# A change to a kernel

A Trainium2 kernel in raw Bass. Each change is traced through the code before it is run; then its result is given, and at the end why.

## The inputs

The reference program's inputs, by name, type and shape:

~~~text
L0_attn_hidden_states: float32 [4, 512, 128]
L0_attn_Wq: float32 [128, 128]
L0_attn_bq: float32 [128]
L0_attn_Wqa: float32 [128, 16]
L0_attn_bqa: float32 [16]
L0_attn_Wk: float32 [128, 128]
L0_attn_bk: float32 [128]
L0_attn_Wka: float32 [128, 16]
L0_attn_bka: float32 [16]
L0_attn_Wt: float32 [128, 128]
L0_attn_bt: float32 [128]
L0_ffn_w_gate: float32 [352, 128]
L0_ffn_w_up: float32 [352, 128]
L0_ffn_w_down: float32 [128, 352]
L0_c: float32 [4, 128]
L0_wmod: float32 [128, 768]
L1_attn_W_in: float32 [2, 512, 128]
L1_attn_conv_w: float32 [2, 256, 4]
L1_attn_conv_b: float32 [2, 256]
L1_attn_W_x: float32 [2, 40, 256]
L1_attn_W_dt: float32 [2, 256, 8]
L1_attn_b_dt: float32 [2, 256]
L1_attn_A_log: float32 [2, 256, 16]
L1_attn_D: float32 [2, 256]
L1_attn_W_out: float32 [2, 128, 256]
L1_ffn_router_w: float32 [8, 128]
L1_ffn_w1: float32 [8, 128, 512]
L1_ffn_b1: float32 [8, 512]
L1_ffn_w2: float32 [8, 512, 128]
L1_ffn_b2: float32 [8, 128]
L1_c: float32 [4, 128]
L1_wmod: float32 [128, 768]
~~~

## The kernel

This version passes the check below. Parts that the changes do not touch are left out, as marked.

~~~python
from contextlib import ExitStack
import numpy as np
import concourse.bass as bass
from concourse import mybir
ALU = mybir.AluOpType
ACT = mybir.ActivationFunctionType
AX = mybir.AxisListType.X
F32 = mybir.dt.float32
BF16 = mybir.dt.bfloat16
U32 = mybir.dt.uint32
P = 128
B, S, D = 4, 512, 128
TB = S // P
NT = B * TB
T = B * S
H = 16
DH = D // H
SCALE = 1.0 / DH ** 0.5
LN_EPS = 1e-5
GATE_MIN = 0.25
FF = 352
QB = 16
QMAX = 6.0
ROUND = 2.0 ** 22
ROUND_LOW = 2.0 ** 22 + 1.0
TIE_DOWN = 1.0 - 2.0 ** -24
L = 2
DI = 2 * D
IC = DI // P
NS = 16
KC = 4
DR = 8
E = 8
HID = 512
HC = HID // P
CAP = max(1, int(S * 2.0 / E) + 1)
V_CT = 0
V_BQ = V_CT + 2 * B
V_BK = V_BQ + 1
V_BQA = V_BK + 1
V_BKA = V_BQA + 1
V_CW = V_BKA + 1
V_CB = V_CW + L * IC * KC
V_BDT = V_CB + L * IC
V_AL = V_BDT + L * IC
V_DV = V_AL + L * IC * NS
NV = V_DV + L * IC
def turns(engine, count):
    yield 0
    with engine.Fori(1, count) as i:
        yield i
def after(engine, semaphore, value):
    if not isinstance(value, int) or value > 0:
        engine.wait_ge(semaphore, value)
class Chain:
    def __init__(self, engine, sem):
        self.engine, self.sem, self.count = engine, sem, 0
    def mark(self, ins):
        ins.then_inc(self.sem, 1)
        self.count += 1
        return self.count
    def need(self, value):
        self.engine.wait_ge(self.sem, value)
    def link(self, ins):
        self.need(self.mark(ins))
def adaln_kernel(nc, x_in, vecs_in, bt_in, b2_in, w_mod_in, w_attn_in, w_ffn_in, w_in_in, w_x_in, w_dt_in,
                 w_out_in, w_router_in, b1_in, w1_in, w2_in, out):
    with ExitStack() as ctx:
        def sb(name, shape, dt=F32):
            return ctx.enter_context(nc.sbuf_tensor(name, shape, dt))
        def sem(name):
            return ctx.enter_context(nc.semaphore(name))
        ps = ctx.enter_context(nc.psum_tensor("ps", [P, 8, 512], F32))
        ident = sb("ident", [P, P])
        ones = sb("ones", [P, P])
        vecs = sb("vecs", [P, NV])
        eps = sb("eps", [P, 1])
        bt_row = sb("bt_row", [1, D])
        w_mod = sb("w_mod", [P, 2, 6 * D])
        w_attn = sb("w_attn", [P, 5, D])
        x_tok = sb("x_tok", [P, NT, D])
        xn = sb("xn", [P, NT, D])
        hT = sb("hT", [P, T])
        silu_c = sb("silu_c", [P, 2 * B])
        mod_cols = sb("mod_cols", [P, 6, B])
        gates = sb("gates", [P, 4, B, D])
        shift_b = sb("shift_b", [P, B, D])
        scale_b = sb("scale_b", [P, B, D])
        stats = sb("stats", [P, NT, 6])
        mv = sb("mv", [P, NT, 2])
        std = sb("std", [P, NT])
        rstd = sb("rstd", [P, NT])
        nmr = sb("nmr", [P, NT])
        tmpA = sb("tmpA", [P, 4096])
        tmpB = sb("tmpB", [P, 4096])
        gate_abs = tmpA[:, 0:4 * B * D].rearrange("p (g b d) -> p g b d", g=4, b=B)
        gate_sign = tmpA[:, 4 * B * D:8 * B * D].rearrange("p (g b d) -> p g b d", g=4, b=B)
        mqT, mkT = tmpA[:, 0:T], tmpA[:, T:2 * T]
        soft = tmpB[:, 0:T].rearrange("p (b s) -> p b s", b=B)
        weighted = tmpB[:, T:T + 512]
        wk_pooled = tmpB[:, T + 512:T + 1024].rearrange("p (b d) -> p b d", b=B)
        wt_pooled = tmpB[:, T + 1024:T + 1536].rearrange("p (b d) -> p b d", b=B)
        bt_gate = sb("bt_gate", [1, B, D])
        sc4 = sb("sc4", [P, 16, B])
        NQW = 6 * D + FF
        w_ffn = sb("w_ffn", [P, NQW])
        q_mag = sb("q_mag", [P, NQW])
        q_amax = sb("q_amax", [P, NQW // QB])
        q_scale = sb("q_scale", [P, 3, NQW // QB])
        q_inv = sb("q_inv", [P, 3, NQW // QB])
        big = sb("big", [P, 2 * IC * T])
        wgT = big[:, 0:2 * FF].rearrange("p (i f) -> p i f", i=2)
        wdT = big[:, 2 * FF:2 * FF + 3 * D].rearrange("p (k d) -> p k d", k=3)
        wd_gated = big[:, 2048:2048 + 3 * B * D].rearrange("p (b k d) -> p b k d", b=B, k=3)
        x4 = big[:, 4096:4096 + 2 * TB * D].rearrange("p (k t d) -> p k t d", k=2, t=TB)
        xqT = big[:, 5120:5120 + 2 * S].rearrange("p (k s) -> p k s", k=2)
        mag_x = big[:, 6144:6144 + TB * D]
        mag_h = big[:, 6656:6656 + 4 * FF].rearrange("p (k f) -> p k f", k=2)
        silu_g = tmpA[:, 0:4 * FF].rearrange("p (h t f) -> p h t f", h=2, t=2)
        hid = tmpB[:, 0:4 * FF].rearrange("p (h t f) -> p h t f", h=2, t=2)
        hqT = tmpB[:, 4 * FF:4 * FF + 12 * P].rearrange("p (h t k n) -> p h t k n", h=2, t=2, k=3)
        KD = [P, P, FF - 2 * P]
        def x_flat(b):
            return x4[:, b % 2, :, :].rearrange("p t d -> p (t d)")
        def hid_flat(pair):
            return hid[:, pair % 2, :, :].rearrange("p t f -> p (t f)")
        w_in = sb("w_in", [P, L, 2 * DI])
        w_x = sb("w_x", [P, L, IC, DR + 2 * NS])
        w_dt = sb("w_dt", [DR, L, DI])
        w_out = sb("w_out", [P, L, IC, D])
        a_neg = sb("a_neg", [P, L, IC, NS])
        uT = tmpA[:].rearrange("p (b i s) -> p b i s", b=B, i=IC)
        zT = tmpB[:].rearrange("p (b i s) -> p b i s", b=B, i=IC)
        dtT = big[:, 0:IC * T].rearrange("p (b i s) -> p b i s", b=B, i=IC)
        dtuT = big[:, IC * T:2 * IC * T].rearrange("p (b i s) -> p b i s", b=B, i=IC)
        SP = S + KC - 1
        XD, DTP = [4, 5], 6
        hs_all = sb("hs_all", [P, 2 * IC * S])
        hs = hs_all[:].rearrange("p (k i s) -> p k i s", k=2, i=IC)
        hc_all = sb("hc_all", [P, 4 * IC * S])
        bc_parts = sb("bc_parts", [96, B, S], BF16)
        bc_mid = hs_all[0:2 * NS, 0:S].bitcast(BF16).rearrange("p (k s) -> p k s", k=2)
        bc_rest = hs_all[0:2 * NS, S:3 * S].rearrange("p (k s) -> p k s", k=2)
        dt_low = hs_all[0:DR, 3 * S:4 * S]
        splus = dtuT
        da = sb("da", [P, 2, IC, S])
        u_pad = hc_all[:, 0:2 * IC * SP].rearrange("p (b i s) -> p b i s", b=2, i=IC)
        hc = hc_all[:].rearrange("p (k i s) -> p k i s", k=4, i=IC)
        row_sel = sb("row_sel", [96, 2 * NS, P], BF16)
        dbu = sb("dbu", [P, 2, IC, S])
        c_row = sb("c_row", [P, 4, S])
        conv = c_row[:].rearrange("p (b i) s -> p b i s", b=2)
        y_sb = sb("y_sb", [P, IC, S])
        h1T = xn[:].rearrange("p t d -> p (t d)")
        DT_AT = [4, 8, 12]
        LAG = 3
        SHARE = [3, 6, 9, 12, 15]
        NORMAL = [n for n in range(NS) if n not in SHARE]
        ROWS_AHEAD, INC_AHEAD, OUT_AT, Y_AT = 3, 3, 5, 2
        DA_BUF = {n: i % 2 for i, n in enumerate(NORMAL)}
        HS_BUF = [n % 3 for n in range(NS - 1)] + [1]
        b_row = w_mod[:, :, 0:S]
        diag_d = shift_b
        hs3 = [hs_all[:, 0:IC * S], hs_all[:, IC * S:2 * IC * S], w_ffn[:, 0:IC * S]]
        YS, DBU, DAP, BB, CB, OUT = 0, 2, 4, 6, 7, 6
        def shares(n):
            return sum(m < n for m in SHARE)
        def normals(n):
            return n - shares(n)
        def rows_before(n):
            return n + sum(m < n + ROWS_AHEAD for m in SHARE)
        ROWS = NS + len(SHARE)
        def since(buf, n):
            return next(d for d in range(1, NS + 1) if buf.get((n - d) % NS) == buf[n])
        HS_SINCE = [since(dict(enumerate(HS_BUF)), n) for n in range(NS)]
        DA_SINCE = {n: since(DA_BUF, n) for n in NORMAL} | {n: since({m: 0 for m in SHARE}, n) for n in SHARE}
        MULT_SINCE = {n: since({m: 0 for m in NORMAL}, n) for n in NORMAL}
        INC_SINCE = {n: since({m: i % 2 for i, m in enumerate(SHARE)}, n) for n in SHARE}
        BE = B * E
        SLOTS = CAP - 1
        w_router = sb("w_router", [P, E])
        w1 = tmpA[:].rearrange("p (e h) -> p e h", e=E)
        w2 = tmpB[:].rearrange("p (e c d) -> p e c d", e=E, c=HC)
        b1 = sb("b1", [P, E * HC])
        s_tok = w_attn[:, 0, :].rearrange("p (t e) -> p t e", t=NT)
        s_perm = w_attn[:, 1, :].rearrange("p (t b e) -> p t b e", t=TB, b=B)
        s_red = sb("s_red", [P, 2, NT])
        s_be = dbu[0:BE, 0, 0, :]
        s_left = dbu[0:BE, 0, 1, :]
        top8 = sb("top8", [BE, 8])
        top_at = sb("top_at", [BE, 8], U32)
        last_at = sb("last_at", [BE, 1])
        token_no = dbu[0:BE, 1, 0, :]
        chosen = dbu[0:BE, 1, 1, :]
        slot_be = hs_all[0:BE, 0:S]
        slot_rows = hs_all[0:BE, S:S + S // 2].bitcast(BF16)
        gate_rest = hs_all[0:BE, 2 * S:3 * S]
        gate_mid = hs_all[0:BE, 3 * S:3 * S + S // 2].bitcast(BF16)
        gate_parts = bc_parts[:, 0, :]
        end_w = hc_all[0:2 * BE, 0:S]
        end_rhs = q_mag[0:2 * BE, 0:B * D].rearrange("p (b d) -> p b d", b=B)
        own_batch = sb("own_batch", [BE, B])
        slot_tok = w_attn[:, 2, :].rearrange("p (t n) -> p t n", t=TB)
        last_tok = w_attn[:, 3, :].rearrange("p (t n) -> p t n", t=TB)
        slot_no = sb("slot_no", [P, P])
        slot_of = sb("slot_of", [P, 1])
        pick = big[:, 0:2 * TB * P].rearrange("p (k t n) -> p k t n", k=2, t=TB)
        place = big[:, 1024:1024 + 2 * S].rearrange("p (k s) -> p k s", k=2)
        xn_b = big[:, 2048:2048 + TB * D].rearrange("p (t d) -> p t d", t=TB)
        xg = big[:, 2560:2560 + 2 * P].rearrange("p (k n) -> p k n", k=2)
        gelu = big[:, 3072:3072 + HC * P].rearrange("p (c n) -> p c n", c=HC)
        y_slots = big[:, 3584:3584 + 2 * D].rearrange("p (k d) -> p k d", k=2)
        xl = big[:, 4096:4096 + BE].rearrange("p (b e) -> p b e", b=B)
        hl = big[:, 4128:4128 + BE * HC].rearrange("p (f b) -> p f b", b=B)
        yl = big[:, 4256:4256 + BE].rearrange("p (b e) -> p b e", b=B)
        gated_sum = big[:, 4608:4608 + S].rearrange("p (t d) -> p t d", t=TB)
        gate_rows = big[:, 5632:5632 + S]
        mod_b = sb("mod_b", [P, 2])
        ACC, SLOT, GATE, XG, HH, YY, XL, HL = range(8)
        ld_vec, ld_mod, ld_x, ld_attn, ld_bt = sem("ld_vec"), sem("ld_mod"), sem("ld_x"), sem("ld_attn"), sem("ld_bt")
        consts = sem("consts")
        c_ready = sem("c_ready")
        mod_mm = sem("mod_mm")
        mod_raw = sem("mod_raw")
        mod_abs = sem("mod_abs")
        mod_done = sem("mod_done")
        stat_ready, std_ready, xn_ready = sem("stat_ready"), sem("std_ready"), sem("xn_ready")
        norm_tr, hT_ready = sem("norm_tr"), sem("hT_ready")
        a_mq, a_mqT, a_mk, a_mkT = (sem(n) for n in ("a_mq", "a_mqT", "a_mk", "a_mkT"))
        a_score, a_bias, a_exp_s, a_pooled = (sem(n) for n in ("a_score", "a_bias", "a_exp_s", "a_pooled"))
        a_out, a_x = sem("a_out"), sem("a_x")
        ld_ffn = sem("ld_ffn")
        nmr_ready = sem("nmr_ready")
        q_x, q_h = ({n: sem(f"{n}_{of}") for n in ("q_scale", "q_divided", "q_mag", "q_rounded", "q_done")}
                    for of in ("x", "h"))
        f_wtr, f_wT, f_wd, f_xn, f_h = (sem(n) for n in ("f_wtr", "f_wT", "f_wd", "f_xn", "f_h"))
        f_tr, f_xqT, f_gu, f_silu, f_hid = (sem(n) for n in ("f_tr", "f_xqT", "f_gu", "f_silu", "f_hid"))
        f_htr, f_hqT, f_down, f_x = (sem(n) for n in ("f_htr", "f_hqT", "f_down", "f_x"))
        ld_mamba = sem("ld_mamba")
        a_exp, a_ready = sem("a_exp"), sem("a_ready")
        LN = ["m_in", "m_u0", "m_z", "m_conv", "m_u", "m_xd", "m_dtl", "m_hi", "m_r1", "m_mid", "m_lo", "m_dtp",
              "m_abs", "m_pos", "m_ln", "m_dt", "m_dtu"]
        sems = [{n: sem(f"{n}_{l}") for n in LN} for l in range(L)]
        c_bb, c_cb, c_bs, c_inc, c_da, c_cs, c_bm, c_scan, c_hc, c_sum, c_y, c_out, c_h = (sem(n) for n in (
            "c_bb", "c_cb", "c_bs", "c_inc", "c_da", "c_cs", "c_bm", "c_scan", "c_hc", "c_sum", "c_y", "c_out", "c_h"))
        pad_ready, decay_zero, diag_ready = sem("pad_ready"), sem("decay_zero"), sem("diag_ready")
        m_back, m_x = sem("m_back"), sem("m_x")
        ld_moe = sem("ld_moe")
        ld_w = sem("ld_w")
        e_rt, e_sh, e_exp, e_s, e_str = (sem(n) for n in ("e_rt", "e_sh", "e_exp", "e_s", "e_str"))
        e_slot, e_slot_tr, e_slot_tok, e_gate, e_hi, e_rest, e_mid, e_lo, e_end = (sem(n) for n in (
            "e_slot", "e_slot_tr", "e_slot_tok", "e_gate", "e_hi", "e_rest", "e_mid", "e_lo", "e_end"))
        last_pe, last_act, l_b1, l_yT, l_end = (sem(n) for n in ("last_pe", "last_act", "l_b1", "l_yT", "l_end"))
        e_gate_rows = sem("e_gate_rows")
        e_batch, e_pick, e_gather, e_xg, e_rows, e_place, e_h, e_g, e_y, e_ye, e_scatter, e_sum, e_drain, e_x = (
            sem(n) for n in ("e_batch", "e_pick", "e_gather", "e_xg", "e_rows", "e_place", "e_h", "e_g", "e_y", "e_ye",
                             "e_scatter", "e_sum", "e_drain", "e_x"))
        dve_chain, pool_chain = sem("dve_chain"), sem("pool_chain")
        stored = sem("stored")
        block = ctx.enter_context(nc.Block())
        def vec(col, n=1):
            return vecs[:, col:col + n]
        @block.sync
        def _(sp):
            sp.dma_start(vecs[:], vecs_in).then_inc(ld_vec, 16)
            sp.dma_start(w_mod[:], w_mod_in).then_inc(ld_mod, 16)
            sp.dma_start(x_tok[:], x_in).then_inc(ld_x, 16)
            sp.dma_start(w_attn[:], w_attn_in).then_inc(ld_attn, 16)
            sp.dma_start(bt_row[:], bt_in).then_inc(ld_bt, 16)
            sp.dma_start(w_ffn[:], w_ffn_in).then_inc(ld_ffn, 16)
            for dst, src in ((w_in, w_in_in), (w_x, w_x_in), (w_dt, w_dt_in), (w_out, w_out_in)):
                sp.dma_start(dst[:], src).then_inc(ld_mamba, 16)
            sp.wait_ge(f_wtr, 1)
            for dst, src in ((w_router[:], w_router_in), (b1[:], b1_in), (end_rhs[0:BE], b2_in)):
                sp.dma_start(dst, src).then_inc(ld_moe, 16)
            sp.wait_ge(c_y, L * B)
            for half in range(2):
                es = slice(half * E // 2, (half + 1) * E // 2)
                sp.dma_start(w1[:, es, :], w1_in[:, es, :]).then_inc(ld_w, 16)
                sp.dma_start(w2[:, es, :, :], w2_in[:, es, :, :]).then_inc(ld_w, 16)
            for b in range(B):
                sp.wait_ge(e_x, b + 1)
                sp.dma_start(out[:, b * TB:(b + 1) * TB, :], x_tok[:, b * TB:(b + 1) * TB, :]).then_inc(stored, 16)
            sp.wait_ge(stored, 16 * B)
        @block.gpsimd
        def _(pool):
            chain = Chain(pool, pool_chain)
            nc.gpsimd.memset(ones[:], 1.0).then_inc(consts, 1)
            nc.gpsimd.memset(eps[:], LN_EPS).then_inc(consts, 1)
            pool.wait_ge(consts, 2)
            nc.gpsimd.affine_select(out=ident[:], in_=ones[:], compare_op=ALU.is_equal, fill=0.0, base=0,
                                    pattern=[[-1, P]], channel_multiplier=1).then_inc(consts, 1)
            nc.gpsimd.iota(slot_no[:], pattern=[[1, P]], base=1, channel_multiplier=0, allow_small_or_imprecise_dtypes=True)
            nc.gpsimd.iota(slot_of[:], pattern=[[0, 1]], base=1, channel_multiplier=1, allow_small_or_imprecise_dtypes=True)
            nc.gpsimd.memset(row_sel[:], 0.0).then_inc(consts, 1)
            for part in range(3):
                pool.wait_ge(consts, 4 + part)
                nc.gpsimd.affine_select(out=row_sel[:], in_=row_sel[:], compare_op=ALU.not_equal, fill=1.0,
                                        base=-2 * NS * part, pattern=[[-1, 2 * NS], [0, P]],
                                        channel_multiplier=1).then_inc(consts, 1)
            def blocks(ap):
                return ap.rearrange("p (n q) -> p n q", q=QB)
            def divide(q, k, buf, slot):
                n = buf.shape[1] // QB
                pool.wait_ge(q["q_scale"], k + 1)
                nc.gpsimd.tensor_tensor(blocks(buf), blocks(buf), q_inv[:, slot, 0:n].unsqueeze(2).to_broadcast([P, n, QB]),
                                        ALU.mult).then_inc(q["q_divided"], 1)
            def rescale(q, k, buf, mag, slot):
                n = buf.shape[1] // QB
                pool.wait_ge(q["q_rounded"], k + 1)
                nc.gpsimd.tensor_tensor(blocks(buf), blocks(mag), q_scale[:, slot, 0:n].unsqueeze(2).to_broadcast([P, n, QB]),
                                        ALU.mult).then_inc(q["q_done"], 1)
            def modulate_x(b):
                pool.wait_ge(f_xn, b + 1)
                chain.link(nc.gpsimd.tensor_tensor(x4[:, b % 2, :, :], x4[:, b % 2, :, :],
                                                   scale_b[:, b, :].unsqueeze(1).to_broadcast([P, TB, D]), ALU.mult))
                nc.gpsimd.tensor_tensor(x4[:, b % 2, :, :], x4[:, b % 2, :, :],
                                        shift_b[:, b, :].unsqueeze(1).to_broadcast([P, TB, D]), ALU.add).then_inc(f_h, 1)
# ... lines 319 to 345 left out
            for l in range(L):
                q = sems[l]
                def dt_times_u(b):
                    pool.wait_ge(q["m_dt"], b + 1)
                    nc.gpsimd.tensor_tensor(dtuT[:, b, :, :], dtT[:, b, :, :], uT[:, b, :, :], ALU.mult).then_inc(q["m_dtu"], 1)
                dt_times_u(0)
                def rows_ready(b, n):
                    pool.wait_ge(c_bs, len(SHARE) * (l * B + b) + shares(n) + 1)
                    pool.wait_ge(q["m_dtu"], b + 1)
                    after(pool, c_scan, NS * (l * B + b) + n - INC_SINCE[n] + 1)
                def increments(b, n):
                    k = shares(n) % 2
                    nc.gpsimd.tensor_tensor(dbu[:, k, :, :], dtuT[:, b, :, :],
                                            b_row[:, k, :].unsqueeze(1).to_broadcast([P, IC, S]),
                                            ALU.mult).then_inc(c_inc, 1)
                for b in turns(pool, B):
                    for n in range(NS):
                        at = NS * (l * B + b) + n
                        if n + INC_AHEAD in SHARE:
                            rows_ready(b, n + INC_AHEAD)
                        pool.wait_ge(c_cs, at + 1)
                        after(pool, c_sum, at - 3)
                        pool.wait_ge(c_scan, at + 1)
                        nc.gpsimd.tensor_tensor(hc[:, n % 4, :, :], hs3[HS_BUF[n]].rearrange("p (i s) -> p i s", i=IC),
                                                c_row[:, n % 4, :].unsqueeze(1).to_broadcast([P, IC, S]),
                                                ALU.mult).then_inc(c_hc, 1)
                        if n + INC_AHEAD in SHARE:
                            increments(b, n + INC_AHEAD)
                        if isinstance(b, int) and n in DT_AT:
# ... lines 375 to 383 left out
        def _(act):
# ... lines 385 to 391 left out
            def magnitudes(q, k, buf, mag):
                act.wait_ge(q["q_divided"], k + 1)
                nc.scalar.activation(mag, buf, ACT.Abs, scale=ROUND).then_inc(q["q_mag"], 1)
# ... lines 395 to 419 left out
            def normalise_x(b):
                act.wait_ge(nmr_ready, 1)
                after(act, f_tr, b - 1)
                for j in range(TB):
                    t = b * TB + j
                    ins = nc.scalar.activation(x4[:, b % 2, j, :], x_tok[:, t, :], ACT.Identity, bias=nmr[:, t:t + 1],
                                               scale=rstd[:, t:t + 1])
                ins.then_inc(f_xn, 1)
            def evacuate_x(b):
                act.wait_ge(f_tr, b + 1)
                after(act, f_gu, 2 * (b - 1))
                nc.scalar.copy(xqT[:, b % 2, :], ps[:, 0, :]).then_inc(f_xqT, 1)
            def evacuate_hidden(pair):
                act.wait_ge(f_htr, pair + 1)
                after(act, f_down, pair - 1)
                src = ps[:, 5:7, 0:3 * P].rearrange("p t (k n) -> p t k n", k=3)
                nc.scalar.copy(hqT[:, pair % 2, :, 0:2, :], src[:, :, 0:2, :])
                nc.scalar.copy(hqT[0:KD[2], pair % 2, :, 2, :], src[0:KD[2], :, 2, :]).then_inc(f_hqT, 1)
# ... lines 438 to 465 left out
            for l in range(L):
# ... lines 467 to 510 left out
                def softplus_log(b):
                    act.wait_ge(q["m_abs"], b + 1)
                    nc.scalar.activation(splus[:, b, :, :], splus[:, b, :, :], ACT.Exp, scale=-1.0).then_inc(q["m_ln"], 1)
                    act.wait_ge(q["m_ln"], 2 * b + 1)
                    nc.scalar.activation(splus[:, b, :, :], splus[:, b, :, :], ACT.Ln, bias=1.0).then_inc(q["m_ln"], 1)
# ... lines 516 to 518 left out
                def store_h(b):
                    act.wait_ge(c_out, l * B + b)
                    cols = slice((b - 1) * S, b * S) if isinstance(b, int) else bass.ds((b - 1) * S, S)
                    nc.scalar.copy(h1T[:, cols], ps[:, OUT, :]).then_inc(c_h, 1)
                for b in turns(act, B):
                    for n in range(NS):
# ... lines 525 to 529 left out
                        act.wait_ge(c_cb, ROWS * (l * B + b) + rows_before(n) + 1)
                        nc.scalar.copy(c_row[:, n % 4, :], ps[:, CB, :]).then_inc(c_cs, 1)
                        for i in range(IC):
                            decay = ps[:, DAP + i, 1:S] if n in SHARE else da[:, DA_BUF[n], i, 1:S]
                            ins = nc.scalar.activation(decay, dtT[:, b, i, 1:S], ACT.Exp, scale=a_neg[:, l, i, n:n + 1])
                        ins.then_inc(c_da, 1)
                        if n + ROWS_AHEAD in SHARE:
                            m = n + ROWS_AHEAD
                            act.wait_ge(c_cb, ROWS * (l * B + b) + rows_before(n) + 2)
                            after(act, c_scan, at + ROWS_AHEAD - INC_SINCE[m] + 1)
                            nc.scalar.copy(b_row[:, shares(m) % 2, :], ps[:, CB, :]).then_inc(c_bs, 1)
                        if n == OUT_AT + 1 and not isinstance(b, int):
                            store_h(b)
                        if isinstance(b, int) and n + 2 in DT_AT:
# ... lines 544 to 566 left out
            def expert_gelu(at, e):
                act.wait_ge(e_h, at + 1)
                after(act, e_y, at)
                for c in range(HC):
                    ins = nc.scalar.activation(gelu[:, c, :], ps[:, HH, c * P:(c + 1) * P], ACT.Gelu,
                                               bias=b1[:, e * HC + c:e * HC + c + 1])
                ins.then_inc(e_g, 1)
            def slot_outputs(at, e):
                act.wait_ge(e_y, at + 1)
                after(act, e_scatter, at - 1)
                nc.scalar.copy(y_slots[:, e % 2, :], ps[:, YY, 0:D]).then_inc(e_ye, 1)
# ... lines 578 to 599 left out
        def _(pe):
# ... lines 601 to 616 left out
            def project(bank, sem_, lhsT, rhs):
                nc.tensor.matmul(ps[:, bank, :], lhsT, rhs, start=True, stop=True).then_inc(sem_, 1)
# ... lines 619 to 626 left out
            pe.wait_ge(ld_attn, 16)
            for b in range(B):
                pe.wait_ge(hT_ready, b + 1)
                project(4 + b, a_mq, w_attn[:, 0, :], hT[:, b * S:(b + 1) * S])
            for b in range(B):
                project(b, a_mk, w_attn[:, 2, :], hT[:, b * S:(b + 1) * S])
            for b in range(B):
                pe.wait_ge(a_mqT, b + 1)
                project(4 + b, a_score, w_attn[:, 1, :], mqT[:, b * S:(b + 1) * S])
            for b in range(B):
                pe.wait_ge(a_pooled, b + 1)
                pe.wait_ge(a_mkT, b + 1)
                pe.wait_ge(a_exp_s, b + 1)
                project(4 + b, a_score, wk_pooled[:, b, :], mkT[:, b * S:(b + 1) * S])
            for b in range(B):
                pe.wait_ge(a_pooled, B + b + 1)
                for j in range(TB):
                    nc.tensor.matmul(ps[:, b, j * P:(j + 1) * P], mqT[:, (b * TB + j) * P:(b * TB + j + 1) * P],
                                     wt_pooled[:, b, :], start=True, stop=False)
                    mm = nc.tensor.matmul(ps[:, b, j * P:(j + 1) * P], ones[0:1, :], bt_gate[:, b, :],
                                          start=False, stop=True)
                mm.then_inc(a_out, 1)
            pe.wait_ge(q_x["q_done"], 1)
            pe.wait_ge(a_x, B)
            for i in range(2):
                for k, n in enumerate(KD):
                    nc.tensor.transpose(ps[:, i, k * P:k * P + n], w_ffn[0:n, (3 * i + k) * D:(3 * i + k + 1) * D],
                                        ident[0:n, 0:n])
            for k, n in enumerate(KD):
                mm = nc.tensor.transpose(ps[0:n, 2, k * P:(k + 1) * P], w_ffn[:, 6 * D + k * P:6 * D + k * P + n], ident[:])
            mm.then_inc(f_wtr, 1)
            def transpose_x(b):
                pe.wait_ge(q_x["q_done"], b + 2)
                after(pe, f_xqT, b)
                pe.wait_ge(f_wT, 3)
                for j in range(TB):
                    mm = nc.tensor.transpose(ps[:, 0, j * P:(j + 1) * P], x4[:, b % 2, j, :], ident[:])
                mm.then_inc(f_tr, 1)
            def gate_and_up(pair):
                b, h = divmod(pair, 2)
                pe.wait_ge(f_xqT, b + 1)
                after(pe, f_silu, pair)
                after(pe, f_hid, pair)
                for i in range(2):
                    for j in range(2):
                        mm = nc.tensor.matmul(ps[:, 1 + 2 * i + j, 0:FF], xqT[:, b % 2, (2 * h + j) * P:(2 * h + j + 1) * P],
                                              wgT[:, i, :], start=True, stop=True)
                mm.then_inc(f_gu, 1)
            def transpose_hidden(pair):
                pe.wait_ge(q_h["q_done"], pair + 1)
                after(pe, f_hqT, pair)
                for j in range(2):
                    for k, n in enumerate(KD):
                        mm = nc.tensor.transpose(ps[0:n, 5 + j, k * P:(k + 1) * P], hid[:, pair % 2, j, k * P:k * P + n],
                                                 ident[:])
                mm.then_inc(f_htr, 1)
            def down(pair):
                pe.wait_ge(f_hqT, pair + 1)
                pe.wait_ge(f_wd, B)
                after(pe, f_x, pair)
                for j in range(2):
                    for k, n in enumerate(KD):
                        mm = nc.tensor.matmul(ps[:, 7, j * P:(j + 1) * P], hqT[0:n, pair % 2, j, k, :],
                                              wd_gated[0:n, pair // 2, k, :], start=(k == 0), stop=(k == 2))
                mm.then_inc(f_down, 1)
            transpose_x(0)
            gate_and_up(0)
            for pair in range(2 * B):
                if pair + 1 < 2 * B:
                    gate_and_up(pair + 1)
                if pair >= 2:
                    down(pair - 2)
                if pair:
                    transpose_hidden(pair - 1)
                if pair % 2 == 0 and pair // 2 + 1 < B:
                    transpose_x(pair // 2 + 1)
            down(2 * B - 2)
            transpose_hidden(2 * B - 1)
            down(2 * B - 1)
            for b in range(B):
                pe.wait_ge(xn_ready, NT + TB * (b + 1))
                pe.wait_ge(f_x, 2 * B)
                for j in range(TB):
                    mm = nc.tensor.transpose(ps[:, b, j * P:(j + 1) * P], xn[:, b * TB + j, :], ident[:])
                mm.then_inc(norm_tr, 1)
            pe.wait_ge(ld_mamba, 64)
            pe.wait_ge(hT_ready, 2 * B)
            pe.wait_ge(consts, 7)
            for l in range(L):
                q = sems[l]
                src = [hT, h1T][l]
                def project_in(b, half):
                    if l:
                        pe.wait_ge(c_h, b + 1)
                    after(pe, q[["m_u0", "m_z"][half]], [2, 1][half] * b)
                    for i in range(IC):
                        mm = nc.tensor.matmul(ps[:, 2 * half + i, :], w_in[:, l, (2 * half + i) * P:(2 * half + i + 1) * P],
                                              src[:, b * S:(b + 1) * S], start=True, stop=True)
                    mm.then_inc(q["m_in"], 1)
                project_in(0, 0)
                for b in range(B + 2):
                    if b >= 2:
                        pe.wait_ge(q["m_dtl"], b - 1)
                        after(pe, q["m_abs"], b - 2)
                        for i in range(IC):
                            mm = nc.tensor.matmul(ps[:, DTP + i, :], w_dt[:, l, i * P:(i + 1) * P], dt_low,
                                                  start=True, stop=True)
                        mm.then_inc(q["m_dtp"], 1)
                    if b < B:
                        project_in(b, 1)
                    if b + 1 < B:
                        project_in(b + 1, 0)
                    if 0 < b <= B:
                        pe.wait_ge(q["m_u"], IC * b)
                        after(pe, q["m_r1"], b - 2)
                        after(pe, q["m_dtl"], b - 2)
                        for i in range(IC):
                            mm = nc.tensor.matmul(ps[0:DR + 2 * NS, XD[(b - 1) % 2], :], w_x[:, l, i, :], uT[:, b - 1, i, :],
                                                  start=(i == 0), stop=(i == IC - 1))
                        mm.then_inc(q["m_xd"], 1)
                pe.wait_ge(q["m_abs"], B)
                pe.wait_ge(q["m_lo"], B)
                def add_skip(b):
                    for i in range(IC):
                        nc.tensor.matmul(ps[:, YS + i, :], diag_d[:, l * IC + i, :], uT[:, b, i, :], start=True, stop=False)
                def add_state(at, n):
                    pe.wait_ge(c_hc, at + 1)
                    for i in range(IC):
                        mm = nc.tensor.matmul(ps[:, YS + i, :], ident[:], hc[:, n % 4, i, :], start=False,
                                              stop=(n == NS - 1))
                    mm.then_inc(c_sum, 1)
                def project_out(b):
                    for i in range(IC):
                        mm = nc.tensor.matmul(ps[:, OUT, :], w_out[:, l, i, :], y_sb[:, i, :], start=(i == 0),
                                              stop=(i == IC - 1 and l == 0))
                    if l:
                        cols = slice(b * S, (b + 1) * S) if isinstance(b, int) else bass.ds(b * S, S)
                        mm = nc.tensor.matmul(ps[:, OUT, :], ident[:], hT[:, cols], start=False, stop=True)
                    mm.then_inc(c_out, 1)
                pe.wait_ge(diag_ready, 1)
                for b in turns(pe, B):
                    for n in range(NS):
                        at = NS * (l * B + b) + n
                        if n in NORMAL:
                            after(pe, c_bm, len(NORMAL) * (l * B + b) + normals(n))
                            if n == OUT_AT + 2:
                                after(pe, c_h, l * B + b)
                            nc.tensor.matmul(ps[:, BB, :], row_sel[:, n, :], bc_parts[:, b, :], start=True,
                                             stop=True).then_inc(c_bb, 1)
                        if (n - 1) % NS + ROWS_AHEAD in SHARE:
                            after(pe, c_bs, len(SHARE) * (l * B + b) + shares(n - 1 + ROWS_AHEAD) + 1)
                        else:
                            after(pe, c_cs, at)
                        nc.tensor.matmul(ps[:, CB, :], row_sel[:, NS + n, :], bc_parts[:, b, :], start=True,
                                         stop=True).then_inc(c_cb, 1)
                        if n == LAG:
                            after(pe, c_y, l * B + b)
                            add_skip(b)
                        if n >= LAG:
                            add_state(at - LAG, n - LAG)
                        elif not isinstance(b, int):
                            add_state(at - LAG, NS + n - LAG)
                        if n + ROWS_AHEAD in SHARE:
                            pe.wait_ge(c_cs, at + 1)
                            nc.tensor.matmul(ps[:, CB, :], row_sel[:, n + ROWS_AHEAD, :], bc_parts[:, b, :], start=True,
                                             stop=True).then_inc(c_cb, 1)
                        if n == OUT_AT and not isinstance(b, int):
                            pe.wait_ge(c_y, l * B + b)
                            pe.wait_ge(c_bm, len(NORMAL) * (l * B + b) + normals(n + 1))
                            project_out(b - 1)
                for n in range(NS - LAG, NS):
                    add_state(NS * (l * B + B - 1) + n, n)
                pe.wait_ge(c_y, l * B + B)
                project_out(B - 1)
            pe.wait_ge(c_h, L * B)
            for b in range(B):
                for j in range(TB):
                    mm = nc.tensor.transpose(ps[:, b, j * P:(j + 1) * P], h1T[:, (b * TB + j) * P:(b * TB + j + 1) * P],
                                             ident[:])
                mm.then_inc(m_back, 1)
            for b in range(B):
                pe.wait_ge(xn_ready, 2 * NT + TB * (b + 1))
                pe.wait_ge(m_x, B)
                for j in range(TB):
                    mm = nc.tensor.transpose(ps[:, b, j * P:(j + 1) * P], xn[:, b * TB + j, :], ident[:])
                mm.then_inc(norm_tr, 1)
            pe.wait_ge(hT_ready, 3 * B)
            pe.wait_ge(ld_moe, 48)
            for t in range(NT):
                mm = nc.tensor.matmul(ps[:, 4, t * E:(t + 1) * E], hT[:, t * P:(t + 1) * P], w_router[:], start=True, stop=True)
            mm.then_inc(e_rt, 1)
            pe.wait_ge(e_s, 1)
            for c in range(TB):
                mm = nc.tensor.transpose(ps[0:BE, 5, c * P:(c + 1) * P],
                                         s_perm[:, c, :, :].rearrange("p b e -> p (b e)"), ident[:])
            mm.then_inc(e_str, 1)
            pe.wait_ge(e_slot, 1)
            for c in range(TB):
                mm = nc.tensor.transpose(ps[:, YY, c * BE:(c + 1) * BE], slot_be[:, c * P:(c + 1) * P], ident[0:BE, 0:BE])
            mm.then_inc(e_slot_tr, 1)
            pe.wait_ge(e_slot_tok, 2)
            for b in range(B):
                for c in range(TB):
                    mm = nc.tensor.matmul(ps[:, XL, b * E:(b + 1) * E], xn[:, b * TB + c, :],
                                          last_tok[:, c, b * E:(b + 1) * E], start=(c == 0), stop=(c == TB - 1))
            mm.then_inc(last_pe, 1)
            def gather(b, at, e):
                pe.wait_ge(e_pick, at + 1)
                pe.wait_ge(e_batch, b + 1)
                after(pe, e_xg, at)
                for c in range(TB):
                    mm = nc.tensor.matmul(ps[:, XG, 0:P], xn_b[:, c, :], pick[:, e % 2, c, :], start=(c == 0),
                                          stop=(c == TB - 1))
                mm.then_inc(e_gather, 1)
            def rows(at, e):
                after(pe, e_place, at)
                nc.tensor.matmul(ps[:, SLOT, :], row_sel[0:BE, bass.ds(at, 1), :].rearrange("p r n -> p (r n)"), slot_rows,
                                 start=True, stop=True)
                nc.tensor.matmul(ps[:, GATE, :], row_sel[:, bass.ds(at, 1), :].rearrange("p r n -> p (r n)"), gate_parts,
                                 start=True, stop=True).then_inc(e_rows, 1)
            def hidden(at, e):
                pe.wait_ge(e_xg, at + 1)
                after(pe, e_g, at)
                for c in range(HC):
                    mm = nc.tensor.matmul(ps[:, HH, c * P:(c + 1) * P], w1[:, e, c * P:(c + 1) * P], xg[:, e % 2, :],
                                          start=True, stop=True)
                mm.then_inc(e_h, 1)
            def outputs(at, e):
                pe.wait_ge(e_g, at + 1)
                after(pe, e_ye, at)
                for c in range(HC):
                    mm = nc.tensor.matmul(ps[:, YY, 0:D], gelu[:, c, :], w2[:, e, c, :], start=(c == 0), stop=(c == HC - 1))
                mm.then_inc(e_y, 1)
            def scatter(b, at, e):
                pe.wait_ge(e_ye, at + 1)
                pe.wait_ge(e_place, at + 1)
                if e == 0:
                    after(pe, e_drain, b)
                for j in range(TB):
                    mm = nc.tensor.matmul(ps[:, ACC, j * P:(j + 1) * P], place[:, e % 2, j * P:(j + 1) * P],
                                          y_slots[:, e % 2, :], start=(e == 0 and j == 0), stop=False)
                mm.then_inc(e_scatter, 1)
                if e == E - 1:
                    pe.wait_ge(e_end, 1)
                    pe.wait_ge(l_end, 1)
                    for j in range(TB):
                        mm = nc.tensor.matmul(ps[:, ACC, j * P:(j + 1) * P], end_w[:, j * P:(j + 1) * P],
                                              end_rhs[:, b, :], start=False, stop=(j == TB - 1))
                    mm.then_inc(e_sum, 1)
            def last_hidden(experts):
                pe.wait_ge(last_act, 1)
                for e in experts:
                    for c in range(HC):
                        mm = nc.tensor.matmul(ps[:, HL, (e * HC + c) * B:(e * HC + c + 1) * B], w1[:, e, c * P:(c + 1) * P],
                                              xl[:, :, e], start=True, stop=True)
                mm.then_inc(last_pe, 1)
            def last_outputs(experts):
                pe.wait_ge(last_act, 2)
                for e in experts:
                    for c in range(HC):
                        mm = nc.tensor.matmul(ps[:, XL, e * B:(e + 1) * B], w2[:, e, c, :], hl[:, e * HC + c, :],
                                              start=(c == 0), stop=(c == HC - 1))
                mm.then_inc(last_pe, 1)
            pe.wait_ge(ld_w, 16 * 4)
            for b in turns(pe, B):
                for e in range(E):
                    at = E * b + e
                    first = isinstance(b, int)
                    if first and e == 0:
                        gather(b, at, e)
                        pe.wait_ge(e_hi, 2)
                        pe.wait_ge(e_lo, 1)
                        rows(at, e)
                        continue
                    hidden(at - 1, (e - 1) % E)
                    if e >= 2:
                        scatter(b, at - 2, e - 2)
                    elif not first:
                        scatter(b - 1, at - 2, E + e - 2)
                    gather(b, at, e)
                    if first and e == 1:
                        last_hidden(range(E // 2))
                    outputs(at - 1, (e - 1) % E)
                    rows(at, e)
                    if first and e == 2:
                        last_hidden(range(E // 2, E))
                    if first and e == 4:
                        last_outputs(range(E // 2))
                    if first and e == 5:
                        last_outputs(range(E // 2, E))
                    if first and e == 7:
                        pe.wait_ge(l_yT, 1)
                        nc.tensor.transpose(ps[0:BE, HL, 0:P], yl.rearrange("p b e -> p (b e)"),
                                            ident[:]).then_inc(last_pe, 1)
            hidden(B * E - 1, E - 1)
            scatter(B - 1, B * E - 2, E - 2)
            outputs(B * E - 1, E - 1)
            scatter(B - 1, B * E - 1, E - 1)
        @block.vector
        def _(dve):
            v = nc.vector
            chain = Chain(dve, dve_chain)
            def layer_norm_stats():
                for t in range(NT):
                    m = chain.mark(v.bn_stats(stats[:, t, :], x_tok[:, t, :]))
                for t in range(NT):
                    chain.need(m - NT + 1 + t)
                    v.bn_aggr(mv[:, t, :], stats[:, t, :]).then_inc(stat_ready, 1)
            def normalise(turn):
                dve.wait_ge(std_ready, turn)
                chain.link(v.reciprocal(rstd[:], std[:]))
                for t in range(NT):
                    v.tensor_scalar(xn[:, t, :], x_tok[:, t, :], mv[:, t, 0:1], rstd[:, t:t + 1], ALU.subtract,
                                    ALU.mult).then_inc(xn_ready, 1)
            def scales(q, buf, slot):
                n = buf.shape[1] // QB
                chain.link(v.tensor_reduce(q_amax[:, 0:n], buf.rearrange("p (n q) -> p n q", q=QB), AX, ALU.max,
                                           apply_absolute_value=True))
                chain.link(v.tensor_scalar(q_scale[:, slot, 0:n], q_amax[:, 0:n], 1.0 / QMAX, 1e-12, ALU.mult, ALU.max))
                chain.link(v.reciprocal(q_inv[:, slot, 0:n], q_scale[:, slot, 0:n]))
                v.tensor_scalar(q_inv[:, slot, 0:n], q_inv[:, slot, 0:n], TIE_DOWN, None, ALU.mult).then_inc(q["q_scale"], 1)
            def round_fp4(q, k, buf, mag):
                dve.wait_ge(q["q_divided"], k + 1)
                dve.wait_ge(q["q_mag"], k + 1)
                chain.link(v.scalar_tensor_tensor(buf, mag, ROUND_LOW, buf, ALU.max, ALU.add))
                v.scalar_tensor_tensor(mag, mag, ROUND_LOW, buf, ALU.max, ALU.subtract).then_inc(q["q_rounded"], 1)
# ... lines 953 to 1019 left out
            def scales_x(b):
                dve.wait_ge(f_h, b + 1)
                dve.wait_ge(q_x["q_done"], b + 1)
                scales(q_x, x_flat(b), 0)
            def add_down(pair):
                dve.wait_ge(f_down, pair + 1)
                xh = x_tok[:, 2 * pair:2 * pair + 2, :]
                v.tensor_tensor(xh, xh, ps[:, 7, 0:2 * P].rearrange("p (t d) -> p t d", t=2), ALU.add).then_inc(f_x, 1)
# ... lines 1028 to 1053 left out
            for l in range(L):
# ... lines 1055 to 1092 left out
                def softplus(b):
                    dve.wait_ge(q["m_ln"], 2 * b + 2)
                    dve.wait_ge(q["m_pos"], b + 1)
                    v.tensor_tensor(dtT[:, b, :, :], dtT[:, b, :, :], splus[:, b, :, :], ALU.add).then_inc(q["m_dt"], 1)
                softplus(0)
                v.memset(ps[:, DAP:DAP + IC, 0:1], 0.0).then_inc(decay_zero, 1)
                def gate_y(b):
                    dve.wait_ge(c_sum, NS * (l * B + b))
                    v.tensor_tensor(y_sb[:], ps[:, YS:YS + IC, :], zT[:, b - 1, :, :], ALU.mult).then_inc(c_y, 1)
                for b in turns(dve, B):
                    for n in range(NS):
                        at = NS * (l * B + b) + n
                        if n in NORMAL:
                            if n == 0:
                                dve.wait_ge(q["m_dtu"], b + 1)
                            dve.wait_ge(c_bb, len(NORMAL) * (l * B + b) + normals(n) + 1)
                            after(dve, c_scan, at - MULT_SINCE[n] + 1)
                            v.tensor_tensor(ps[:, DBU:DBU + IC, :], dtuT[:, b, :, :],
                                            ps[:, BB, :].unsqueeze(1).to_broadcast([P, IC, S]),
                                            ALU.mult).then_inc(c_bm, 1)
                        if n == Y_AT and not isinstance(b, int):
                            gate_y(b)
                        dve.wait_ge(c_da, at + 1)
                        after(dve, c_hc, at - HS_SINCE[n] + 1)
                        if n in NORMAL:
                            dve.wait_ge(c_bm, len(NORMAL) * (l * B + b) + normals(n) + 1)
                            decay = da[:, DA_BUF[n], :, :].rearrange("p i s -> p (i s)")
                            step = ps[:, DBU:DBU + IC, :].rearrange("p i s -> p (i s)")
                        else:
                            dve.wait_ge(c_inc, len(SHARE) * (l * B + b) + shares(n) + 1)
                            decay = ps[:, DAP:DAP + IC, :].rearrange("p i s -> p (i s)")
                            step = dbu[:, shares(n) % 2, :, :].rearrange("p i s -> p (i s)")
                        v.tensor_tensor_scan(hs3[HS_BUF[n]], decay, step, 0.0, ALU.mult, ALU.add).then_inc(c_scan, 1)
# ... lines 1126 to 1173 left out
            def load_batch(b):
                after(dve, e_gather, E * b)
                after(dve, e_xg, E * b)
                v.tensor_copy(xn_b, xn[:, bass.ds(b * TB, TB), :])
                v.tensor_copy(mod_b[:], mod_cols[:, 4:6, bass.ds(b, 1)].rearrange("p i b -> p (i b)")).then_inc(e_batch, 1)
            def add_batch(b):
                dve.wait_ge(e_sum, b)
                v.tensor_tensor(gated_sum, ps[:, ACC, :].rearrange("p (t d) -> p t d", t=TB),
                                gates[:, 3, bass.ds(b - 1, 1), :].to_broadcast([P, TB, D]), ALU.mult).then_inc(e_drain, 1)
                dve.wait_ge(e_drain, b)
                xb = x_tok[:, bass.ds((b - 1) * TB, TB), :]
                v.tensor_tensor(xb, xb, gated_sum, ALU.add).then_inc(e_x, 1)
            def one_hot_rows(at, e):
                dve.wait_ge(e_rows, at + 1)
                dve.wait_ge(e_gate_rows, at + 1)
                after(dve, e_scatter, at - 1)
                v.scalar_tensor_tensor(place[:, e % 2, :], ps[:, SLOT, :], slot_of[:, 0:1], gate_rows, ALU.is_equal,
                                       ALU.mult).then_inc(e_place, 1)
# ... lines 1192 to 1257 left out
def kernel(**inputs):
    import concourse.bacc as bacc
    from concourse.bass_utils import run_bass_kernel_spmd
    nc = bacc.Bacc("TRN2", target_bir_lowering=False, num_devices=1)
    arrays = {n: np.ascontiguousarray(a) for n, a in _layout(inputs).items()}
    args = {n: nc.dram_tensor(n, a.shape, mybir.dt.from_np(a.dtype), kind="ExternalInput").ap()
            for n, a in arrays.items()}
    out = nc.dram_tensor("out", (P, NT, D), F32, kind="ExternalOutput").ap()
    adaln_kernel(nc, *args.values(), out)
    r = run_bass_kernel_spmd(nc, [arrays], core_ids=[0])
    return r.results[0]["out"].transpose(1, 0, 2).reshape(B, S, D)
~~~

## The check

Each version is built for the chip and then run in the instruction-level simulator with its race detector on. The run must end, and the outputs must be finite and agree with the reference within bounds. A version can fail by a data race, a semaphore race, a deadlock, NaN or inf, wrong values, a read of memory that it has not written, or a refusal by the build. The simulator fills memory that was never written with NaN and refuses most reads of bytes that still belong to an earlier tile. The race detector takes semaphore waits and drains, with what follows from them, as order. Queue order serves between TensorE's matmuls and transposes, except in the row-tile case below; on another engine it does not order a compute instruction's write after an earlier compute instruction's read, whatever the distance. It also counts as data races, when nothing orders them, two engines on one PSUM bank and 32-partition quadrant, reads included; two matmuls from different row tiles of one tiling mode into one bank and quadrant; and two Pool instructions in which different Q7 cores both read or both write the same 16 partitions, the cores being counted from each operand's start partition. A wait on an engine's compute instruction covers its earlier compute instructions. Most reads of SBUF or PSUM bytes last written under another tensor's name are refused, padding included.

## Change 1, to the kernel above

~~~diff
--- before.py
+++ after.py
@@ -154,7 +154,7 @@
         h1T = xn[:].rearrange("p t d -> p (t d)")
         DT_AT = [4, 8, 12]
         LAG = 3
-        SHARE = [3, 6, 9, 12, 15]
+        SHARE = []
         NORMAL = [n for n in range(NS) if n not in SHARE]
         ROWS_AHEAD, INC_AHEAD, OUT_AT, Y_AT = 3, 3, 5, 2
         DA_BUF = {n: i % 2 for i, n in enumerate(NORMAL)}
~~~

### Trace

1. The diff has one hunk: `SHARE = [3, 6, 9, 12, 15]` becomes `SHARE = []`. It alters `NORMAL`, `DA_BUF`, `shares`, `normals`, `rows_before`, `ROWS`, the tables `DA_SINCE`, `MULT_SINCE` and `INC_SINCE`, the targets on `c_bb`, `c_cb`, `c_bm`, `c_bs` and `c_inc`, and the use of PSUM banks 2-3 (`DBU`), 4-5 (`DAP`), 6 (`BB`, `OUT`) and 7 (`CB`). Buffers `da`, `dbu` and `b_row` are affected too.

2. Tables. `NORMAL` is 0..15, `shares(n)` is 0, `normals(n)` is n, `rows_before(n)` is n and `ROWS` is 16. `DA_BUF[n]` is n % 2, so each `DA_SINCE` is 2, also across the wrap (0 finds 14). `MULT_SINCE` is 1 everywhere. `INC_SINCE` is empty. `HS_BUF` is unchanged. No `since` call runs without a match.

3. Does any wait name a semaphore nobody raises? `c_bs` is raised only under `n + ROWS_AHEAD in SHARE`, and `c_inc` only in `increments`. Their printed waits sit under the same memberships or in the `else` of `if n in NORMAL`. None is emitted.

4. Do the CB counts agree? PE issues one CB matmul per n, after `after(pe, c_cs, at)`. ACT waits `c_cb` for 16*(l*B+b)+n+1, which is at+1. For l=0, b=0, n=0 that is 1; for b=1, n=6 it is 23; for l=1, b=3, n=15 it is 128. All are met exactly.

5. Do BB and DBU hold? PE waits `c_bm` for at before BB(n), so multiply n-1 has left bank 6. The multiply waits `c_bb` for at+1 and `c_scan` for at, so scan n-1 has left banks 2-3. At n=0 of a later batch this is the last scan of the previous batch. The multiply has one PSUM input and one SBUF input, and the scan takes `da` from SBUF and `step` from PSUM; both are legal. Part of ACT's waits ahead of `c_row` and `da` is left out, so `da` reuse is not judged there.

6. Bank 6 has two roles: `BB, CB, OUT = 6, 7, 6`. Is `OUT` still protected from BB? In batch turn b >= 1, PE at n=5 issues BB(5), later waits `c_bm` for 16*(l*B+b)+6, which is multiply 5, and runs `project_out(b - 1)` into bank 6. The guard against the next BB is `if n == OUT_AT + 2: after(pe, c_h, l * B + b)`, at n=7. Formerly 6 was in `SHARE`, so no BB matmul came between. Now n=6 is in `NORMAL`: its `c_bm` wait of 16*(l*B+b)+6 is already met, and BB(6) is written with `start=True` over the whole bank. `c_h` has not been awaited.

7. Is `store_h` perhaps ordered before BB(6)? At n=6, ACT first waits `c_cb` for at+1. That is CB(6), issued on PE after BB(6). The Trainium skill's tensor-engine page states that matmuls complete in program order, so the copy follows BB(6). It therefore reads the broadcast B row for state 6 in place of the projected output. Wrong `h1T` values follow for batches 0 to 2 of each layer.

8. Is there an unordered access as well? The DVE multiply at n=6 reads `ps[:, BB, :]`, bank 6 on all quadrants, after `c_bb` at+1 and `c_scan` at. It has no wait on `c_h`. ACT's `store_h` reads bank 6 after `c_out` and `c_cb` at+1. PE's CB(6) depends on multiply 5 at most, through `c_bm`, and not on multiply 6. Nothing printed on ACT requires multiply 6 or scan 6: the exponent for n=6 must itself precede scan 6. The two reads of one bank are thus unordered. The Trainium skill's PSUM page counts reads against reads by ScalarE and VectorE on one bank and quadrant as a collision.

9. Can a cycle stop the run before this? `project_out` needs `c_y` from n=2 and multiply 5, which needs scan 4; its CB and BB rows are already issued. PE at n=7 waits `c_h`, which ACT raises at n=6 from rows already issued. No cycle appears. Batch 0 calls neither `project_out` in the loop nor `store_h`, so it goes through.

10. Ranking: from batch 1 of layer 0, the ACT copy and the DVE multiply share bank 6 without order. The replaced output is equally certain, but shows only in the comparison after the run, while the race detector meets the bank conflict during it. A data race is forecast, with wrong values behind it.

Verdict before the run: it fails with a data race (chance of passing: 3 in 100).

### Result

The version failed with a data race.

~~~text
PsumBankConflict: PSUM bank conflict (core 0): Activation READ(ps) and the earlier DVE READ(ps) both use PSUM bank 6, partitions 0-31, and nothing orders them: the earlier instruction is DVE instruction #387 and engine Activation is only synchronized with DVE instructions through #385.
Prior Instruction I-4419 : DVE TensorTensor wait:S[c_scan]>=R[DVE_tmp_4406] out=[dt.float32@ps_set+1024:[[4096, 128], [1, 1024]]] in=[dt.float32@big_set:R[DVE_tmp_4350][[8192, 128], [1, 1024]], dt.float32@ps_set+3072:[[4096, 128], [0, 2], [1, 512]]] op=AluOpType.mult  update:S[c_bm]++1
Current Instruction I-1025 : ACT TensorCopy out=[dt.float32@xn_set:R[Activation_tmp_1032][[2048, 128], [1, 512]]] in=[dt.float32@ps_set+3072:[[4096, 128], [1, 512]]]  update:S[c_h]++1
~~~

## Trying a fix

Step 8 found this: ACT `I-1025` is `store_h` reading bank 6, DVE `I-4419` the BB multiply, synchronized through #385 only. As step 6 shows, the `c_h` guard must precede BB(6). `store_h` must then precede ACT's `c_cb` wait for CB(6), or the engines deadlock.

~~~diff
--- before.py
+++ after.py
@@ -539,5 +539,5 @@
                             after(act, c_scan, at + ROWS_AHEAD - INC_SINCE[m] + 1)
                             nc.scalar.copy(b_row[:, shares(m) % 2, :], ps[:, CB, :]).then_inc(c_bs, 1)
-                        if n == OUT_AT + 1 and not isinstance(b, int):
+                        if n == OUT_AT and not isinstance(b, int):
                             store_h(b)
                         if isinstance(b, int) and n + 2 in DT_AT:
@@ -770,5 +770,5 @@
                         if n in NORMAL:
                             after(pe, c_bm, len(NORMAL) * (l * B + b) + normals(n))
-                            if n == OUT_AT + 2:
+                            if n == OUT_AT + 1:
                                 after(pe, c_h, l * B + b)
                             nc.tensor.matmul(ps[:, BB, :], row_sel[:, n, :], bc_parts[:, b, :], start=True,
~~~

BB(6) now waits for the copy, and multiply 6 waits for BB(6); multiply 5 precedes `project_out` through `c_bm`. The copy at n=5 follows the exponents for scan 5 and needs only `project_out`, whose multiply 5 needs scan 4, so no cycle appears. `c_h` counts stay unchanged. The remaining risk is a left-out ACT wait, such as the one for `da` reuse, that does not suit sixteen normal states. A pass is likely. Chance of passing: 88 in 100.

The patched version passed the check.

The run confirms that these waits order bank 6 without a deadlock, in the simulator only, not on a chip. The patch cures the fault: BB(6) follows the copy. It gives up overlap: CB(6) and `c_row` for n=6 wait behind the copy. "the `c_h` guard must precede BB(6)" holds only while `OUT` shares bank 6; with `SHARE` empty no state uses the `DAP` banks, so `OUT` might take one, but the `decay_zero` memset and the `XD` matmuls of the next layer also write there and would have to be ordered against it. The left-out `da` wait was only a named risk.

## Why change 1 failed

The deciding rule, from the check's text and the Trainium skill's PSUM page, is that unordered reads by two engines of one bank and quadrant can collide, and the check counts them as a data race. Before the change, n=6 in `SHARE` sent its B row through bank 7, so the guard at n=7 stood before the first BB matmul after `project_out`.

By that page, when the reads overlap on a chip, `PSUM_COLLISION` is raised and they mostly return wrong data. BB(6) also replaces the output before the copy on any run (chip: not run).

The trace in hindsight. The forecast was right. Steps 6 and 8 decided it and hold: the guard comes one state late, and ACT is ordered after "multiply 5 at most". DVE issues a multiply and a scan per state here, which fits #385 against #387. Recounted: `c_cb` reaches 23 at b=1, n=6 and 128 at the end of layer 1.

Step 5 left `da` reuse open because ACT waits are left out; the pass with `SHARE` still empty settles it for the checker. Step 7's second fault, the replaced output, is not shown by the failing run; the patched version lacks it, because PE awaits `c_h` before BB(6).

To carry over. When a change to a step list such as `SHARE` turns a step into a user of a PSUM bank with two roles, recheck every guard tied to a fixed step number, here `n == OUT_AT + 2`. Order both the overwriting matmul and the other engine's read against the evacuation of that bank, and check that the evacuation does not itself wait for a row issued behind the guard.
